# A change to a kernel

A Trainium2 kernel in raw Bass. Each change is traced through the code before it is run; then its result is given, and at the end why.

## The inputs

From the reference program:

~~~python
kernel_name = 'mk_metaformer_d2_conv_nhwc512_r4_d45907'
~~~

The reference program's inputs, by name, type and shape:

~~~text
x: float32 [8, 24, 24, 128]
L0_conv_wq_w: float32 [16, 128]
L0_conv_wq_b: float32 [16]
L0_conv_wk_w: float32 [16, 128]
L0_conv_wk_b: float32 [16]
L0_conv_wv_w: float32 [16, 128]
L0_conv_wv_b: float32 [16]
L0_conv_out_w: float32 [128, 16]
L0_conv_out_b: float32 [128]
L0_conv_w_bias_table: float32 [24, 24]
L0_ffn_router: float32 [128, 8]
L0_ffn_shared_gate: float32 [128, 64]
L0_ffn_shared_up: float32 [128, 64]
L0_ffn_shared_down: float32 [64, 128]
L0_ffn_W_gate: float32 [8, 128, 64]
L0_ffn_W_up: float32 [8, 128, 64]
L0_ffn_W_down: float32 [8, 64, 128]
L1_conv_Wq: float32 [128, 16]
L1_conv_Wk: float32 [128, 16]
L1_conv_Wv: float32 [128, 128]
L1_conv_gamma: float32 [1]
L1_ffn_switch_w: float32 [16, 128]
L1_ffn_switch_b: float32 [16]
L1_ffn_expert_w: float32 [16, 128, 128]
L1_ffn_expert_b: float32 [16, 128]
~~~

## The kernel

This version passes the check below. Parts that the changes do not touch are left out, as marked.

~~~python
from contextlib import ExitStack
import concourse.bass as bass
from concourse import mybir
F32 = mybir.dt.float32
F32R = mybir.dt.float32r
BF16 = mybir.dt.bfloat16
I32 = mybir.dt.int32
ALU = mybir.AluOpType
ACT = mybir.ActivationFunctionType
AX = mybir.AxisListType
B, S, C = 8, 24, 128
SS = S * S
N = B * SS
P = 128
NT = N // P
# ... lines 16 to 18 left out
E2, H2 = 8, 64
NB2 = E2 // 2 + 1
E1 = 16
CAP = int(1.2 * N / E1)
SR = P
SLOTS = E1 * 3 * SR
GT = 9
CH = 3 * P
HALF = SS // 2
NB_SS = -(-SS // P)
EPS_C, EPS_T = 1e-6, 1e-5
K_ID, K_TRI, K_ONE, K_DIAG, K_SEL, K_SGN, K_PRI, K_EB = 0, 128, 256, 384, 480, 992, 994, 1026
K_N = K_EB + 16
K_COLS = K_N + NT
class Steps:
    def __init__(self, eng, sem):
        self.eng, self.sem, self.base, self.n = eng, sem, 0, 0
    def did(self, ins):
        ins.then_inc(self.sem, 1)
        self.n += 1
    def wait(self):
        self.eng.wait_ge(self.sem, self.base + self.n)
    def enter(self, i, per):
        self.start, self.per = self.base + self.n, per
        self.base, self.n = self.start + i * per, 0
    def leave(self, trips):
        assert self.n == self.per, (self.n, self.per)
        self.base, self.n = self.start + trips * self.per, 0
def metaformer_kernel(nc, A, out):
    ctx = ExitStack()
    with ctx:
        def sb(name, shape, dt=F32):
            return ctx.enter_context(nc.sbuf_tensor(name, shape, dt))
        early, early_sems = ExitStack(), []
        def sem(name):
            early_sems.append(early.enter_context(nc.semaphore(name)))
            return early_sems[-1]
        def sems(name, n=2):
            return [sem(f"{name}{j}") for j in range(n)]
# ... lines 58 to 62 left out
        konst = sb("konst", [P, K_COLS])
        ident = konst[:, K_ID:K_ID + P]
# ... lines 65 to 67 left out
        sm_all = sb("sm", [P, NG, 6, GT])
        rstd_all = sb("rstd", [P, NG, GT])
        st, sm, rstd = ([a[:, g] for g in range(NG)] for a in (st_all, sm_all, rstd_all))
        xTf = [sb(f"xTf{p}", [P, CH]) for p in range(2)]
        wide0 = sb("wide0", [P, 2 * NB_SS * NB_SS * P])
        wide1 = sb("wide1", [P, N], F32R)
        wide2 = sb("wide2", [P, N], F32R)
        neg_half = sb("neg_half", [P, 13])
# ... lines 76 to 81 stand in the diff
            norm_moments(d, ins, n, p, rows, eps, var_ok, mean)
        def norm_moments(d, ins, n, p, rows, eps, var_ok, mean=0.5):
            moments(d, ins, st[p][:rows, 0:n, :], sm[p], n, rows, eps, var_ok, mean)
        def moments(d, ins, s, m, n, rows, eps, var_ok, mean):
            d.did(ins)
            d.wait()
            d.did(nc.vector.tensor_tensor(m[:rows, 1, :n], s[:, :, 1], s[:, :, 4], ALU.subtract))
            d.did(nc.vector.tensor_tensor(m[:rows, 0, :n], s[:, :, 1], s[:, :, 4], ALU.add))
            d.did(nc.vector.tensor_tensor(m[:rows, 2, :n], s[:, :, 2], s[:, :, 5], ALU.add))
            d.wait()
            d.did(nc.vector.tensor_tensor(m[:rows, 3, :n], m[:rows, 1, :n], m[:rows, 1, :n], ALU.mult))
            d.did(nc.vector.tensor_scalar(m[:rows, 4, :n], m[:rows, 0, :n], mean, None, ALU.mult))
            d.wait()
            d.did(nc.vector.scalar_tensor_tensor(m[:rows, 3, :n], m[:rows, 3, :n], C / 4.0, m[:rows, 2, :n],
                                                 ALU.mult, ALU.add))
            d.wait()
            nc.vector.tensor_scalar(m[:rows, 5, :n], m[:rows, 3, :n], 1.0 / C, eps,
                                    ALU.mult, ALU.add).then_inc(var_ok, 1)
# ... lines 100 to 103 left out
        def norm_apply(src, n, p, rows, xn_ok):
            for t in range(n):
                ins = nc.vector.tensor_scalar(xn[p][:rows, t, :], src[:, t, :], sm[p][:rows, 4, t:t + 1],
                                              rstd[p][:rows, t:t + 1], ALU.subtract, ALU.mult)
            ins.then_inc(xn_ok, 1)
        wkvq = sb("wkvq", [C, 3 * HID])
        bkvq = sb("bkvq", [G96, T96 * 3 * HID])
        wo = sb("wo", [33, C])
        tabT = sb("tabT", [G96, S])
        Wmix = sb("Wmix", [G96, G96])
        wcol = 2 * NB2 * P - P
# ... lines 115 to 121 stand in the diff
        gam = sb("gam", [P, 1])
        ew = sb("ew", [C, E1, C])
        eb = sb("eb", [P, E1, C])
        ebr = sb("ebr", [E1, C])
        W_QK, W_V = wcol, wcol + C
        ld = sem("ld")
        ld2 = sem("ld2")
        local = ExitStack()
        ctx.callback(local.close)
        def lsb(name, shape, dt=F32):
            return local.enter_context(nc.sbuf_tensor(name, shape, dt))
# ... lines 133 to 146 left out
        xa_in = sems("xa_in", B)
        xaT_ps, xaT_ok, var_ok, rstd_ok, kvq_ps, scl_ok, kvq_ok, wc_ps, wc_ok, cen = (
            sem(n) for n in "xaT_ps xaT_ok var_ok rstd_ok kvq_ps scl_ok kvq_ok wc_ps wc_ok cen".split())
        dve1, msk = sem("dve1"), sem("msk")
        wo0 = sem("wo0")
        ldi, ldw, ldb = sem("ldi"), sem("ldw"), sem("ldb")
        LOADS2 = 9
        ldt, ldk, ldo, ldr, lds = (sem(n) for n in "ldt ldk ldo ldr lds".split())
        with nc.Block() as block:
            @block.sync
            def _(sp):
                for b in range(B):
                    sp.dma_start(xall[:, T96 * b:T96 * (b + 1), :],
                                 A["x"][b].rearrange("(t r) w c -> (r w) t c", r=4)).then_inc(xa_in[b], 16)
                    if b == 0:
                        sp.dma_start(ident, A["konst"][:, K_ID:K_ID + P]).then_inc(ldi, 16)
                        sp.dma_start(wkvq[:], A["wkvq"]).then_inc(ldw, 16)
                    if b == 2:
                        sp.dma_start(bkvq[:], A["bkvq"].to_broadcast([G96, T96 * 3 * HID])).then_inc(ldb, 16)
                for k in range(4):
                    sp.dma_start(tabT[k * S:(k + 1) * S, :], A["tabT"]).then_inc(ldt, 16)
                sp.dma_start(konst[:, K_ID + P:], A["konst"][:, K_ID + P:]).then_inc(ldk, 16)
                sp.wait_ge(wo0, 1)
                sp.dma_start(wo[0:HID, :], A["woT"]).then_inc(ldo, 16)
                sp.dma_start(wo[32:33, :], A["ob"].rearrange("(o c) -> o c", o=1)).then_inc(ldo, 16)
                sp.dma_start(R[:], A["x"].rearrange("b h w c -> (b h w) c").rearrange(
                    "(t p) c -> p t c", p=P)).then_inc(ldr, 16)
                sp.dma_start(wstage[:], A["wstage"]).then_inc(lds, 16)
            @block.gpsimd
            def _(pool):
                nc.gpsimd.memset(wo[:], 0.0).then_inc(wo0, 1)
                nc.gpsimd.memset(neg_half[:], -0.5).then_inc(msk, 1)
                nc.gpsimd.memset(half1[:], -0.5).then_inc(msk, 1)
                nc.gpsimd.memset(wide0[0:33, 2 * SS:N], 1.0).then_inc(msk, 1)
                pool.wait_ge(msk, 3)
                def add_bias(b):
                    pool.wait_ge(scl_ok, b + 1)
                    nc.gpsimd.tensor_tensor(kvq[:, b], scaled[b % 2][:].rearrange("p (t d) -> p t d", t=T96),
                                            bkvq[:].rearrange("p (t d) -> p t d", t=T96), ALU.add).then_inc(kvq_ok, 1)
                for i in range(B // 2):
                    at = slice(2 * T96 * i, 2 * T96 * (i + 1))
                    pool.wait_ge(var_ok, i + 1)
                    nc.gpsimd.tensor_tensor(rstd1[:, at], sm1[:, 3, at], half1[:], ALU.pow).then_inc(rstd_ok, 1)
                    if i == 0:
                        pool.wait_ge(ldb, 16)
                    else:
                        add_bias(2 * i - 2)
                        add_bias(2 * i - 1)
                add_bias(B - 2)
                add_bias(B - 1)
            @block.vector
            def _(dve):
                d = Steps(dve, dve1)
                def variances(i):
# ... lines 201 to 205 left out
                    d.wait()
# ... lines 207 to 209 left out
                    d.wait()
                    d.did(nc.vector.tensor_tensor(sm1[:, 2, at], sm1[:, 0, at], sm1[:, 0, at], ALU.mult))
                    d.wait()
                    d.did(nc.vector.scalar_tensor_tensor(sm1[:, 2, at], sm1[:, 2, at], C / 4.0, sm1[:, 1, at],
                                                         ALU.mult, ALU.add))
                    d.wait()
                    nc.vector.tensor_scalar(sm1[:, 3, at], sm1[:, 2, at], 1.0 / C, EPS_C,
                                            ALU.mult, ALU.add).then_inc(var_ok, 1)
                def scale(b):
# ... lines 219 to 222 left out
                    nc.vector.tensor_tensor(scaled[b % 2][:].rearrange("p (t d) -> p t d", t=T96),
                                            bank[KB[b % 3]][:G96, :T96 * 3 * HID].rearrange("p (t d) -> p t d", t=T96),
                                            rstd1[:, T96 * b:T96 * (b + 1)].unsqueeze(2).to_broadcast([G96, T96, 3 * HID]),
                                            ALU.mult).then_inc(scl_ok, 1)
                dve.wait_ge(ldi, 16)
                nc.vector.tensor_scalar(centre[:], ident, -1.0 / C, None, ALU.add).then_inc(cen, 1)
# ... lines 229 to 239 left out
            def _(pe):
# ... lines 241 to 272 left out
            def _(act):
                def copy1(b):
                    act.wait_ge(xaT_ps, b + 1)
                    if b >= 2:
                        act.wait_ge(kvq_ps, b - 1)
                    nc.scalar.activation(xaT[b % 2].rearrange("c (h n) -> c h n", h=2),
                                         psum[b % 2][:].rearrange("c (h n) -> c h n", h=2)[:, :, :HALF],
                                         ACT.Copy).then_inc(xaT_ok, 1)
                copy1(0)
                act.wait_ge(wc_ps, 1)
                nc.scalar.activation(wc[:], bank[7][:, :3 * HID], ACT.Copy).then_inc(wc_ok, 1)
                for b in range(1, B):
                    copy1(b)
# ... lines 286 to 294 left out
        ksub, eks, ekvs, eqs, tab, wmix = (sem(n) for n in "ksub eks ekvs eqs tab wmix".split())
        mix_ps, qTs, y_ok, tok_ps, tok_ok, ones2 = (sem(n) for n in "mix_ps qTs y_ok tok_ps tok_ok ones2".split())
        y_in = sems("y_in")
        TOK = (6, 7, 0, 1)
        dve2 = sem("dve2")
        kv4 = kvq[:].rearrange("p b t (x d) -> p b t x d", x=3)
        split_h = sem("split_h")
        def btd(a):
            return a[:].rearrange("p b (t d) -> p b t d", t=T96)
        def half(a, h):
            return a[:, 4 * h:4 * h + 4].rearrange("p b (t d) -> p b t d", t=T96)
        var3, rs3, dve3, nm3 = (sem(n) for n in "var3 rs3 dve3 nm3".split())
        xn3 = sems("xn3")
        nmr3 = [lsb(f"nmr3_{g}", [P, GT]) for g in range(2)]
        with nc.Block() as block:
            @block.vector
            def _(dve):
# ... lines 312 to 320 left out
                d.wait()
                for h in range(2):
                    nc.vector.tensor_tensor(half(ek, h), kv4[:, 4 * h:4 * h + 4, :, 0, :],
                                            kx[:].unsqueeze(1).to_broadcast([G96, 4, T96, HID]),
                                            ALU.subtract).then_inc(ksub, 1)
# ... lines 326 to 329 left out
                nc.vector.tensor_tensor(Wmix[:].rearrange("p (k i) -> p k i", k=4),
                                        konst[:G96, K_DIAG:K_DIAG + G96].rearrange("p (k i) -> p k i", k=4),
                                        tabT[:].unsqueeze(1).to_broadcast([G96, 4, S]), ALU.mult).then_inc(wmix, 1)
                for h in range(2):
                    dve.wait_ge(eks, h + 1)
                    nc.vector.tensor_tensor(half(ekv, h), half(ek, h), kv4[:, 4 * h:4 * h + 4, :, 1, :],
                                            ALU.mult).then_inc(ekvs, 1)
                for h in range(2):
# ... lines 338 to 340 left out
                    d.wait()
                    d.did(nc.vector.reciprocal(m[:, 0], m[:, 1]))
                    d.wait()
                    nc.vector.tensor_tensor(y[h][:], bank[3 * h + 1][:TD, :CH], m[:, 0], ALU.mult).then_inc(y_ok, 1)
# ... lines 345 to 358 left out
            def _(act):
# ... lines 360 to 365 left out
                for h in range(2):
                    act.wait_ge(mix_ps, h + 1)
                    nc.scalar.activation(mt[:, 2 * h], bank[3 * h + 2][:TD, :CH], ACT.Copy).then_inc(qTs, 1)
                act.wait_ge(ones2, 1)
                for h in range(2):
# ... lines 371 to 376 left out
                    if h == 0:
                        act.wait_ge(lds, 16)
                        nc.scalar.activation(gu_w[0][:], wstage[:], ACT.Copy).then_inc(split_h, 1)
# ... lines 380 to 387 left out
            def _(pool):
                nc.gpsimd.memset(ytok[:, :2 * SS], 1.0).then_inc(ones2, 1)
                for g in range(NG):
                    pool.wait_ge(var3, g + 1)
                    norm_rstd(GT, g, P, rs3)
                    if g < 2:
                        pool.wait_ge(rs3, g + 1)
                        nc.gpsimd.tensor_tensor(nmr3[g][:], sm[g][:, 4, :], rstd[g][:], ALU.mult).then_inc(nm3, 1)
            @block.sync
            def _(sp):
                sp.dma_start(wd[:, 0:NB2 - 1, :], A["wd"].rearrange("(k p) c -> p k c", p=P)).then_inc(ld2, 16)
                sp.dma_start(wd[0:H2, NB2 - 1, :], A["wd_s"]).then_inc(ld2, 16)
                sp.dma_start(rt2[:], A["rt2"]).then_inc(ld2, 16)
                sp.wait_ge(ones2, 1)
                for h in range(2):
                    sp.wait_ge(y_ok, h + 1)
                    for t in range(0, T96, 2):
                        to = ytok[0:HID, :].rearrange("d (b t n) -> d b t n", b=B, t=T96)
                        sp.dma_start(to[:, 4 * h:4 * h + 4, t, :],
                                     y[h][t * HID:(t + 1) * HID, :].rearrange("d (b n) -> d b n", b=4)
                                     ).then_inc(y_in[h], 16)
                sp.dma_start(rt1[:], A["rt1"]).then_inc(ld2, 16)
                sp.dma_start(rb1[:], A["rb1"].rearrange("(o e) -> o e", o=1).to_broadcast([P, E1])).then_inc(ld2, 16)
                sp.dma_start(gam[:], A["gam"].rearrange("(o e) -> o e", o=1).to_broadcast([P, 1])).then_inc(ld2, 16)
                sp.dma_start(ew[:], A["ew"]).then_inc(ld2, 16)
                sp.dma_start(eb[:], A["eb"].rearrange("(o e) c -> o e c", o=1).to_broadcast([P, E1, C])).then_inc(ld2, 16)
                sp.dma_start(ebr[:], A["eb"]).then_inc(ld2, 16)
                sp.wait_ge(ld2, 16 * LOADS2)
            @block.tensor
            def _(pe):
# ... lines 418 to 442 left out
        var5, rs5, xn5, dve5, k0 = (late_sem(n) for n in "var5 rs5 xn5 dve5 k0".split())
# ... lines 444 to 447 left out
        lg2 = sb("lg2", [P, NT, E2])
        mx = [sb(f"mx{p}", [P, NB_SS - 1 + P]) for p in range(2)]
        pt_tiles = [wide0[:, p * NB_SS * NB_SS * P:(p + 1) * NB_SS * NB_SS * P].rearrange("j (k i) -> j k i", k=NB_SS)
                    for p in range(2)]
        nomax = sb("nomax", [33, SS])
        local = ExitStack()
        ctx.callback(local.close)
# ... lines 455 to 463 stand in the diff
        EARLY = TH // TB
        d8, ex8 = ([a[:, h * TH:(h + 1) * TH] for h in range(2)] for a in (
            lsb("d8", [P, NT, E2]), lsb("ex8", [P, NT, E2])))
        weights = lsb("weights", [P, NT, E2])
        w8 = [lsb(f"w8_{k}", [P, TH, E2]) for k in range(3)]
        col = [lsb(f"col{k}", [P, TH]) for k in range(2)]
        TOP2_STEPS = 15
        def wide(c):
            return c[:].unsqueeze(2).to_broadcast([P, TH, E2])
        def first_max(d, v, oh, tmp, m):
            pri = konst[:, K_PRI:K_PRI + E2].unsqueeze(1).to_broadcast([P, TH, E2])
            d.did(nc.vector.tensor_tensor(tmp[:], v, wide(m), ALU.is_equal))
            d.wait()
            d.did(nc.vector.tensor_tensor(tmp[:], tmp[:], pri, ALU.mult))
            d.wait()
            d.did(nc.vector.tensor_reduce(m[:], tmp[:], AX.X, ALU.max))
            d.wait()
            d.did(nc.vector.tensor_tensor(oh[:], tmp[:], wide(m), ALU.is_equal))
            d.wait()
        def choose(d, h):
            lg = lg2[:, h * TH:(h + 1) * TH, :]
            d.did(nc.vector.tensor_reduce(col[0][:], lg, AX.X, ALU.max))
            d.wait()
            nc.vector.tensor_tensor(d8[h], lg, wide(col[0]), ALU.subtract).then_inc(sl3, 1)
            first_max(d, lg, w8[0], w8[2], col[0])
            d.eng.wait_ge(sl3, h + 1)
            d.did(nc.vector.scalar_tensor_tensor(lg, w8[0][:], -1.0e30, d8[h], ALU.mult, ALU.add))
            d.wait()
            d.did(nc.vector.tensor_reduce(col[1][:], lg, AX.X, ALU.max))
            d.wait()
            first_max(d, lg, w8[1], w8[2], col[1])
            d.did(nc.vector.tensor_tensor(w8[0][:], w8[0][:], w8[1][:], ALU.add))
        def weigh(d, h):
            d.eng.wait_ge(ex3, h + 1)
            d.did(nc.vector.tensor_reduce(col[0][:], ex8[h], AX.X, ALU.add))
            d.wait()
            d.did(nc.vector.reciprocal(col[1][:], col[0][:]))
            d.did(nc.vector.tensor_tensor(w8[1][:], w8[0][:], ex8[h], ALU.mult))
# ... lines 502 to 513 stand in the diff
                    dve.wait_ge(rs3, g + 1)
                    dve.wait_ge(tr3, 3 * (g - 1))
                    for t in range(GT):
                        ins = nc.vector.tensor_scalar(xn[g % 2][:, t, :], R[:, GT * g + t, :], sm[g][:, 4, t:t + 1],
                                                      rstd[g][:, t:t + 1], ALU.subtract, ALU.mult)
                        if t % 3 == 2:
                            ins.then_inc(xn3[g % 2], 1)
                def low_halves3(g):
                    for u in range(3 * g, 3 * g + 3):
                        dve.wait_ge(xt3, u + 1)
                        at = slice(CH * u, CH * (u + 1))
                        nc.vector.tensor_tensor(xTL[:, at], bank[CB[u % 6]][:, :CH], xTH[:, at].bitcast(F32),
                                                ALU.subtract).then_inc(xl3, 1)
# ... lines 527 to 547 left out
            def _(act):
                for i in range(TRIPS3):
                    for u in range(6):
                        q, n = u % 2, 3 * i + u // 2
                        act.wait_ge(tr3, 6 * i + u + 1)
                        if n:
                            act.wait_ge(lm3[q], n)
                        nc.scalar.activation(xTf[q][:], bank[CB[u]][:, :CH], ACT.Copy)
                        nc.scalar.activation(xTH[:, slice(CH * (6 * i + u), CH * (6 * i + u + 1))], bank[CB[u]][:, :CH],
# ... lines 557 to 563 stand in the diff
                    q = u % 2
                    pe.wait_ge(xt3, 6 * i + u + 1)
                    if u % 3 == 0 and i:
                        pe.wait_ge(lg3[u // 3], i)
                    for t in range(3):
                        k = 3 * (u % 3) + t
                        last = nc.tensor.matmul(bank[2 + u // 3][:, k * E2:(k + 1) * E2], xTf[q][:, t * P:(t + 1) * P],
                                                rt2[:], start=True, stop=True)
                    last.then_inc(lm3[q], 1)
                for i in range(TRIPS3):
                    for u in range(6):
                        pe.wait_ge(xn3[u // 3], 3 * i + u % 3 + 1)
                        if i:
                            pe.wait_ge(xl3, u + 1)
                        for t in range(3):
                            last = nc.tensor.transpose(bank[CB[u]][:, t * P:(t + 1) * P],
                                                       xn[u // 3][:, 3 * (u % 3) + t, :], ident)
                        last.then_inc(tr3, 1)
                        if u:
                            logits(i, u - 1)
                    logits(i, 5)
        with nc.Block() as block:
            @block.vector
            def _(dve):
                d = Steps(dve, dve3b)
# ... lines 589 to 610 stand in the diff
                for b in range(NT // TB):
# ... lines 612 to 642 stand in the diff
                firsts += [(Q[q][:, SS:], 0.0) for q in range(3)]
                firsts += [(V[p][64:P, NB_SS - 1, :C], 0.0) for p in range(2)]
                firsts += [(V[p][:, :, C:C + 1], 1.0) for p in range(2)] + [(carry[:], 0.0)]
# ... lines 646 to 785 stand in the diff
                        for t in range(3 * (u % 3), 3 * (u % 3) + 3):
                            ins = nc.vector.bn_stats(st[g][:, t, :], R[:, GT * g + t, :])
                        if u % 3 == 2:
                            norm_moments(f, ins, GT, g, P, EPS_C, var5)
                    elif u < 9:
                        if u == 6:
                            dve.wait_ge(rs5, 1)
                        for t in range(3 * (u - 6), 3 * (u - 6) + 3):
                            ins = nc.vector.tensor_scalar(xn[0][:, t, :], R[:, t, :], sm[0][:, 4, t:t + 1],
                                                          rstd[0][:, t:t + 1], ALU.subtract, ALU.mult)
# ... lines 796 to 808 stand in the diff
        PT = pt_tiles
        PT_AT = [0, P - SS % P]
        hT, lT = wide1, wide2
        SPLIT = 5
        gidx = sb("gidx", [P, NT], I32)
        prob = sb("prob", [P, NT])
# ... lines 815 to 828 left out
        var6, rs6, xn6, t_ps, t_hi, t_lo, qk_ps, sh_ok, st_ok, qk_in = (
            late_sem(n) for n in "var6 rs6 xn6 t_ps t_hi t_lo qk_ps sh_ok st_ok qk_in".split())
        qk_in = [qk_in, late_sem("qk_in1")]
        no_max = late_sem("no_max")
        v_ps, v_ok, e_ps, mx_ok, mT, mH, mL, et_ps, pt_ok, pv, o_ok, k6 = (
            late_sem(n) for n in "v_ps v_ok e_ps mx_ok mT mH mL et_ps pt_ok pv o_ok k6".split())
        l_tr, l_xt, l_ps, lg_ok, d6, ex6, oh6, cnt6, cr6, sx6, rr5, r6 = (
            late_sem(n) for n in "l_tr l_xt l_ps lg_ok d6 ex6 oh6 cnt6 cr6 sx6 rr5 r6".split())
# ... lines 837 to 842 left out
        GROUP = ((0, 9), (9, 18), (18, 31), (31, 36))
        FIRST2 = GROUP[2][0]
        TAIL = ((18, 21), (21, 24), (24, 27), (27, 31), (31, 34), (34, 36))
# ... lines 846 to 876 left out
        xnT, trT, cpT, lcT, bsT = (late_sem(n) for n in "xnT trT cpT lcT bsT".split())
        in7, st7 = late_sems("in7", E1), late_sems("st7", NYE)
        tr7, xt7, ym7, ye7 = (late_sem(n) for n in "tr7 xt7 ym7 ye7".split())
        dw9, wt9, wc9, q9, s9, b9 = (late_sem(n) for n in "dw9 wt9 wc9 q9 s9 b9".split())
# ... lines 881 to 885 left out
        def halves(ap, rows=P):
# ... lines 887 to 895 left out
        def ahead(n):
            g, chunks = ((n + 3) // 2, (0, 1)) if n % 2 else ((n + 2) // 2, (2,))
            return (g, chunks) if 0 <= g < NG else (None, ())
# ... lines 899 to 914 left out
        def tail_xT(c):
            first, end = TAIL[c]
# ... lines 917 to 921 left out
        with nc.Block() as block:
            @block.gpsimd
            def _(pool):
# ... lines 925 to 942 left out
                def rstd6(g):
# ... lines 944 to 947 left out
                    nc.gpsimd.tensor_tensor(nmr[p][:], sm[p][:, 4, :], rstd[p][:], ALU.mult).then_inc(rs6, 1)
                def rstd_tail(g):
# ... lines 950 to 953 left out
                    nc.gpsimd.tensor_tensor(nmrT[:, at], smT[g - 2][:, 4, :], rstdT[:, at], ALU.mult).then_inc(rs6, 1)
# ... lines 955 to 965 left out
                for t in range(GT * ROUTED):
                    nc.gpsimd.indirect_dma_start(
                        fetched[t // GT][:, t % GT, :], None, slots,
                        bass.IndirectOffsetOnAxis(gidx[:, t:t + 1], 0)).then_inc(ga8[t // 3], 16)
            @block.sync
            def _(sp):
# ... lines 972 to 989 left out
                def put_dense(first, end, done):
                    sp.wait_ge(d8o, done)
                    sp.dma_start(out_t[:, first:end, :], R[:, first:end, :]).then_inc(o8, 16)
# ... lines 993 to 1005 left out
            def _(dve):
# ... lines 1007 to 1020 left out
                def stack(n):
# ... lines 1022 to 1024 left out
                    nc.vector.scalar_tensor_tensor(
                        sQK[n % 2][:].rearrange("r (h n) -> r h n", h=2), halves(psum[2]), konst[:, K_SGN + 1:K_SGN + 2],
                        sH[n % 2][:].bitcast(F32).rearrange("r (h n) -> r h n", h=2),
                        ALU.mult, ALU.subtract).then_inc(st_ok, 1)
                def low_row(n):
                    dve.wait_ge(mH, n + 1)
                    nc.vector.tensor_tensor(K[n % 3][96:97, :SS], psum[1][0:1, :SS], K[n % 3][64:65, :SS].bitcast(F32),
                                            ALU.subtract).then_inc(mL, 1)
                def attended(n, ks):
                    blocks = i_blocks(n)
                    dve.wait_ge(pv, NB_SS * n + ks[-1] + 1)
                    for k in ks:
                        _, m, _, lo = blocks[k]
# ... lines 1038 to 1040 left out
                    o_step.wait()
                    for k in ks:
                        _, m, tile, lo = blocks[k]
                        o = bank[6 + k // 3][lo:lo + m, k % 3 * (C + 1):k % 3 * (C + 1) + C]
                        at = R[lo:lo + m, tile, :]
                        nc.vector.scalar_tensor_tensor(at, o, rs[n % 2][lo:lo + m, k:k + 1], at,
                                                       ALU.mult, ALU.add).then_inc(o_ok, 1)
                def low_halves(n):
                    g, chunks = ahead(n)
                    for c in chunks:
                        dve.wait_ge(t_hi, 3 * g + c + 1)
                        at = slice(g * GN + c * CH, g * GN + (c + 1) * CH)
                        nc.vector.tensor_tensor(lT[:, at], bank[4 + c % 2][:, :CH], hT[:, at].bitcast(F32),
                                                ALU.subtract).then_inc(t_lo, 1)
                def add_bias(g, c):
                    dve.wait_ge(l_ps, 3 * g + c + 1)
                    nc.vector.tensor_tensor(lg[g % 2][:, 3 * c:3 * c + 3, :],
                                            l_bank(g, c)[:, CH:CH + 3 * E1].rearrange("p (t e) -> p t e", e=E1),
                                            rb1[:].unsqueeze(1).to_broadcast([P, 3, E1]), ALU.add).then_inc(lg_ok, 1)
                def add_bias_tail(g):
                    n = group_size(g)
                    dve.wait_ge(lcT, (4, 6)[g - 2])
                    nc.vector.tensor_tensor(route("lg", g), bank[4][:, :n * E1].rearrange("p (t e) -> p t e", e=E1),
                                            rb1[:].unsqueeze(1).to_broadcast([P, n, E1]), ALU.add).then_inc(bsT, 1)
                def route_max(g):
# ... lines 1066 to 1071 left out
                    r.wait()
# ... lines 1073 to 1206 left out
                def moments_tail(g, ins):
                    first, end = GROUP[g]
# ... lines 1209 to 1305 left out
            def _(act):
# ... lines 1307 to 1370 left out
                def normalise_tail(c):
                    first, end = TAIL[c]
# ... lines 1373 to 1377 left out
                def copy_tail(c):
                    first, end = TAIL[c]
# ... lines 1380 to 1420 left out
            def _(pe):
# ... lines 1422 to 1540 left out
                def transposes_tail(c):
# ... lines 1542 to 1544 left out
                    first, end = TAIL[c]
# ... lines 1546 to 1548 left out
                def logits_tail(c):
                    pe.wait_ge(cpT, c + 1)
                    first, end = TAIL[c]
# ... lines 1552 to 1676 left out
def constants():
# ... lines 1678 to 1687 left out
    high = np.where(row < 64, row < 32, row % 32 < 16)
# ... lines 1689 to 1731 left out
~~~

## The check

Each version is built for the chip and then run in the instruction-level simulator with its race detector on. The run must end, and the outputs must be finite and agree with the reference within bounds. A version can fail by a data race, a semaphore race, a deadlock, NaN or inf, wrong values, a read of memory that it has not written, or a refusal by the build. The simulator fills memory that was never written with NaN and refuses most reads of bytes that still belong to an earlier tile.

## Change 1, to the kernel above

~~~diff
--- before.py
+++ after.py
@@ -76,6 +76,7 @@
         psum = [ctx.enter_context(nc.psum_tensor(f"ps{j}", [P, 1024], F32)) for j in range(4)]
         bank = [psum[j // 2][:, (j % 2) * 512:(j % 2) * 512 + 512] for j in range(8)]
         slots = nc.dram_tensor("slots", [2 * SLOTS + N, C], F32, kind="Internal").ap()
+        combine_w = nc.dram_tensor("combine_w", [E2, N], F32, kind="Internal").ap()
         def norm_stats(d, src, n, p, rows, eps, var_ok, mean=0.5):
             for t in range(n):
                 ins = nc.vector.bn_stats(st[p][:rows, t, :], src[:, t, :])
@@ -115,7 +116,7 @@
         wstage = sb("wstage", [C, wcol + 2 * C])
         gu_w = [sb(f"gu_w{h}", [C, wcol + 2 * C], F32R) for h in range(2)]
         wd = sb("wd", [P, NB2, C])
-        sel = sb("sel", [P, E2 // 2 * P], F32R)
+        wdH, wdL = (sb(n, [P, NB2, C], F32R) for n in ("wdH", "wdL"))
         rt2 = sb("rt2", [C, E2])
         rt1 = sb("rt1", [C, E1])
         rb1 = sb("rb1", [P, E1])
@@ -455,9 +456,10 @@
         xTH, xTL = wide1, wide2
         lm3, lg3 = sems("lm3"), sems("lg3")
         tr3, xt3, xl3 = (sem(n) for n in "tr3 xt3 xl3".split())
-        dve3b, ex3, spl3, cps3, cH3, cL3, cz3, sl3, wz3 = (
-            sem(n) for n in "dve3b ex3 spl3 cps3 cH3 cL3 cz3 sl3 wz3".split())
-        cT = lsb("cT", [P, N], F32R)
+        dve3b, ex3, spl3, cps3, cH3, wdh, sl3, wz3 = (
+            sem(n) for n in "dve3b ex3 spl3 cps3 cH3 wdh sl3 wz3".split())
+        cs, cin = sems("cs"), sems("cin")
+        cT = lsb("cT", [E2, N])
         CB = [0, 1, 4, 5, 6, 7]
         TB = 4
         TH = NT // 2
@@ -502,12 +504,17 @@
             d.wait()
             nc.vector.tensor_tensor(weights[:, h * TH:(h + 1) * TH], w8[1][:], wide(col[1]),
                                     ALU.mult).then_inc(spl3, 1)
+        cB = [pt_tiles[0][:, 0:E2 // 2, 0:CH], pt_tiles[1][:, 0:E2 // 2, P:P + CH]]
+        def spread(sp, c):
+            at = slice(CH * c, CH * (c + 1))
+            by_half = combine_w[:, at].rearrange("(k two) n -> two k n", two=2)
+            for half in range(2):
+                sp.dma_start(cB[c % 2][H2 * half:H2 * (half + 1)],
+                             by_half[half:half + 1].to_broadcast([H2, E2 // 2, CH])).then_inc(cin[c % 2], 16)
         with nc.Block() as block:
             @block.gpsimd
             def _(pool):
                 nc.gpsimd.memset(wd[H2:P, NB2 - 1, :], 0.0).then_inc(wz3, 1)
-                pool.wait_ge(wz3, 1)
-                nc.gpsimd.memset(cT[:].bitcast(F32), 0.0).then_inc(cz3, 1)
             @block.vector
             def _(dve):
                 def apply(g):
@@ -557,7 +564,6 @@
                                              ACT.Copy).then_inc(xt3, 1)
                 act.wait_ge(sl3, 1)
                 nc.scalar.activation(ex8[0], d8[0], ACT.Exp).then_inc(ex3, 1)
-                nc.scalar.activation(sel[:], konst[:, K_SEL:K_SEL + E2 * H2], ACT.Copy)
             @block.tensor
             def _(pe):
                 def logits(i, u):
@@ -589,22 +595,29 @@
                 d.n = TOP2_STEPS
                 choose(d, 1)
                 weigh(d, 1)
-                for b in range(NT // TB):
-                    dve.wait_ge(cH3, b + 1)
-                    at = slice(b * TB * P, (b + 1) * TB * P)
-                    nc.vector.tensor_tensor(cT[32:32 + E2, at], bank[b % 8][:E2, :], cT[0:E2, at].bitcast(F32),
-                                            ALU.subtract).then_inc(cL3, 1)
+            @block.sync
+            def _(sp):
+                for j, (first, end) in enumerate(((0, EARLY), (EARLY, NT // TB))):
+                    at = slice(first * TB * P, end * TB * P)
+                    sp.wait_ge(cH3, end)
+                    sp.dma_start(combine_w[:, at], cT[:, at]).then_inc(cs[j], 16)
+                    if j == 0:
+                        sp.wait_ge(cs[0], 16)
+                        for c in range(2):
+                            spread(sp, c)
+                sp.wait_ge(cs[1], 16)
             @block.scalar
             def _(act):
                 def high_weights(first, end):
                     for b in range(first, end):
                         act.wait_ge(cps3, b + 1)
-                        nc.scalar.activation(cT[0:E2, b * TB * P:(b + 1) * TB * P], bank[b % 8][:E2, :],
+                        nc.scalar.activation(cT[:, b * TB * P:(b + 1) * TB * P], bank[b % 8][:E2, :],
                                              ACT.Copy).then_inc(cH3, 1)
-                act.wait_ge(cz3, 1)
                 high_weights(0, EARLY)
                 act.wait_ge(sl3, 2)
                 nc.scalar.activation(ex8[1], d8[1], ACT.Exp).then_inc(ex3, 1)
+                act.wait_ge(wz3, 1)
+                nc.scalar.activation(wdH[:], wd[:], ACT.Copy).then_inc(wdh, 1)
                 high_weights(EARLY, NT // TB)
             @block.tensor
             def _(pe):
@@ -612,31 +625,36 @@
                     if b == EARLY:
                         pe.wait_ge(spl3, 2)
                     if b >= 8:
-                        pe.wait_ge(cL3, b - 7)
+                        pe.wait_ge(cH3, b - 7)
                     for t in range(TB):
                         last = nc.tensor.transpose(bank[b % 8][:E2, t * P:(t + 1) * P], weights[:, b * TB + t, :], ident)
                     last.then_inc(cps3, 1)
-        s4 = [lsb(f"s4_{q}", [P, CH]) for q in range(2)]
+        s4 = [wstage[:, q * CH:(q + 1) * CH] for q in range(2)]
         t4 = [lsb(f"t4_{q}", [P, CH]) for q in range(2)]
-        h4 = [lsb(f"h4_{q}", [P, CH]) for q in range(2)]
-        y4 = [lsb(f"y4_{p}", [P, CH]) for p in range(2)]
-        g_ps, u_ps, s_ok, h_ok, dn, yS, zt = (sems(n) for n in "g_ps u_ps s_ok h_ok dn yS zt".split())
-        cb_ps, t_ok, R_ok = sem("cb_ps"), sem("t_ok"), sem("R_ok")
+        hH = [lsb(f"hH{q}", [P, CH], F32R) for q in range(3)]
+        hL = [lsb(f"hL{q}", [P, CH], F32R) for q in range(3)]
+        y4 = [xTf[p][:] for p in range(2)]
+        g_ps, u_ps, s_ok, t_ok, h_ok, hh_ok, hl_ok, dn, yS, zt, R_ok, wdl = (
+            sem(n) for n in "g_ps u_ps s_ok t_ok h_ok hh_ok hl_ok dn yS zt R_ok wdl".split())
         zrow = lsb("zrow", [P, 12, C])
         z4, zf4 = sem("z4"), sem("zf4")
         ZFILLS = SLOTS // (SR * 12) + NT // 12
-        TRIPS = N // CH // 2
-        UB = 2 * NB2
-        UPT = 2 * (NB2 - 1)
-        UPS = NB2 - 1
-        def use(i, u):
-            return u % 2, NB2 * i + u // 2
-        def rows(k):
-            return P if k < NB2 - 1 else H2
+        CHUNKS = N // CH
+        UNITS = CHUNKS * NB2
+        LAG = 3
+        def shared(u):
+            return u % NB2 == NB2 - 1
+        def pair(u):
+            return (NB2 - 1) * (u // NB2) + u % NB2
+        def pair_unit(v):
+            return v // (NB2 - 1) * NB2 + v % (NB2 - 1)
+        def held(u):
+            return bank[u % 2][0:H2, :CH] if shared(u) else bank[2 + pair(u) % 3][:, :CH]
+        def rows(u):
+            return H2 if shared(u) else P
         with nc.Block() as block:
             @block.gpsimd
             def _(pool):
-                nc.gpsimd.memset(zrow[:], 0.0).then_inc(z4, 1)
                 z = Steps(pool, k0)
                 firsts = [(K[q][:], 0.0) for q in range(3)] + [(Q[q][64:97, :], 0.0) for q in range(3)]
                 firsts += [(Q[q][r:r + 1, :], -1.0) for q in range(3) for r in (64, 96)]
@@ -646,140 +664,141 @@
                 firsts += [(mx[p][:], 0.0) for p in range(2)] + [(nomax[:], 0.0)]
                 firsts += [(pt_tiles[p][64:P, NB_SS - 1, :], 0.0) for p in range(2)]
                 firsts += [(pt_tiles[0][:, :, SS:], 0.0), (pt_tiles[1][:, :, :P - SS % P], 0.0)]
-                for ap, value in firsts:
-                    z.did(nc.gpsimd.memset(ap.bitcast(F32), value))
-                    z.wait()
+                for u in range(UNITS):
+                    if shared(u):
+                        continue
+                    v, c = pair(u), u // NB2
+                    pool.wait_ge(cin[c % 2], 32 * (c // 2 + 1))
+                    pool.wait_ge(s_ok, u + 1)
+                    if v >= 2:
+                        pool.wait_ge(h_ok, pair_unit(v - 2) + 1)
+                    nc.gpsimd.tensor_tensor(t4[v % 2][:], cB[c % 2][:, u % NB2, :], s4[u % 2], ALU.mult).then_inc(t_ok, 1)
+                    if v == 8:
+                        nc.gpsimd.memset(zrow[:], 0.0).then_inc(z4, 1)
+                    elif v > 8 and v - 9 < len(firsts):
+                        ap, value = firsts[v - 9]
+                        pool.wait_ge(t_ok, v + 1)
+                        z.did(nc.gpsimd.memset(ap.bitcast(F32), value))
+                        z.wait()
+                assert len(firsts) <= 39
+                z.wait()
                 for g in range(BEFORE):
                     pool.wait_ge(var5, g + 1)
                     norm_rstd(GT, g, P, rs5)
             @block.sync
             def _(sp):
+                for c in range(2, 4):
+                    sp.wait_ge(t_ok, (NB2 - 1) * (c - 1))
+                    spread(sp, c)
                 sp.wait_ge(z4, 1)
-                for k in range(SLOTS // (SR * 12)):
-                    sp.dma_start(slots[k * SR * 12:(k + 1) * SR * 12, :].rearrange("(p t) c -> p t c", t=12),
-                                 zrow[:SR]).then_inc(zf4, 16)
-                for k in range(NT // 12):
-                    first = SLOTS + k * P * 12
-                    sp.dma_start(slots[first:first + P * 12, :].rearrange("(p t) c -> p t c", t=12),
-                                 zrow[:]).then_inc(zf4, 16)
+                for c in range(4, CHUNKS):
+                    sp.wait_ge(t_ok, (NB2 - 1) * (c - 1))
+                    spread(sp, c)
+                    for k in range(4 * (c - 4), min(4 * (c - 3), SLOTS // (SR * 12))):
+                        sp.dma_start(slots[k * SR * 12:(k + 1) * SR * 12, :].rearrange("(p t) c -> p t c", t=12),
+                                     zrow[:SR]).then_inc(zf4, 16)
+                    if c - 8 in range(NT // 12):
+                        first = SLOTS + (c - 8) * P * 12
+                        sp.dma_start(slots[first:first + P * 12, :].rearrange("(p t) c -> p t c", t=12),
+                                     zrow[:]).then_inc(zf4, 16)
                 sp.wait_ge(zf4, 16 * ZFILLS)
             @block.tensor
             def _(pe):
-                def tokens(i, u):
-                    return bass.ds(CH * (2 * i + u // NB2), CH)
-                def product3(o, w, at, emptied=None):
+                def product3(o, w, at):
                     nc.tensor.matmul(o, gu_w[0][:, w], xTH[:, at], start=True, stop=False)
                     nc.tensor.matmul(o, gu_w[0][:, w], xTL[:, at], start=False, stop=False)
-                    if emptied is not None:
-                        pe.wait_ge(t_ok, emptied)
                     return nc.tensor.matmul(o, gu_w[1][:, w], xTH[:, at], start=False, stop=True)
-                def feed(i, u):
-                    q, n = use(i, u)
-                    k = u % NB2
-                    pe.wait_ge(s_ok[q], n)
-                    if any(v % NB2 == NB2 - 1 for v in (u - 2, u + UB - 2)):
-                        pe.wait_ge(h_ok[q], n)
-                    emptied = UPT * i + (NB2 - 1) * (u // NB2) + k if k < NB2 - 1 else None
-                    product3(bank[q][:, :CH], slice(2 * k * P, (2 * k + 1) * P), tokens(i, u), emptied
-                             ).then_inc(g_ps[q], 1)
-                    if k < NB2 - 1:
-                        nc.tensor.matmul(bank[4][:, :CH], sel[:, k * P:(k + 1) * P], cT[:, tokens(i, u)],
-                                         start=True, stop=True).then_inc(cb_ps, 1)
-                        pe.wait_ge(h_ok[q], n)
-                        product3(bank[2 + q][:, :CH], slice((2 * k + 1) * P, (2 * k + 2) * P),
-                                 tokens(i, u)).then_inc(u_ps[q], 1)
-                def down(i, u):
-                    q, n = use(i, u)
-                    k, p = u % NB2, u // NB2
-                    if k == 0:
-                        pe.wait_ge(yS[p], i)
-                    pe.wait_ge(h_ok[q], n + 1)
-                    nc.tensor.matmul(bank[5 + p][:, :CH], wd[:, k, :], h4[q][:],
-                                     start=k == 0, stop=k == NB2 - 1).then_inc(dn[q], 1)
-                def back(i, p):
-                    pe.wait_ge(yS[p], i + 1)
-                    if p == 0:
-                        pe.wait_ge(R_ok, 2 * i)
-                    else:
-                        pe.wait_ge(R_ok, 2 * i + 1)
+                def feed(u):
+                    c, k = divmod(u, NB2)
+                    tokens = slice(CH * c, CH * (c + 1))
+                    if u >= 2:
+                        pe.wait_ge(s_ok, u - 1)
+                        if shared(u - 2):
+                            pe.wait_ge(hl_ok, u - 1)
+                    product3(bank[u % 2][:, :CH], slice(2 * k * P, (2 * k + 1) * P), tokens).then_inc(g_ps, 1)
+                    if not shared(u):
+                        v = pair(u)
+                        if v >= 3:
+                            pe.wait_ge(hl_ok, pair_unit(v - 3) + 1)
+                        product3(bank[2 + v % 3][:, :CH], slice((2 * k + 1) * P, (2 * k + 2) * P), tokens).then_inc(u_ps, 1)
+                def down(u):
+                    c, k = divmod(u, NB2)
+                    o, q = bank[5 + c % 2][:, :CH], u % 3
+                    if k == 0 and c >= 2:
+                        pe.wait_ge(yS, c - 1)
+                    if u == 0:
+                        pe.wait_ge(wdl, 1)
+                    pe.wait_ge(hh_ok, u + 1)
+                    nc.tensor.matmul(o, wdH[:, k, :], hH[q][:], start=k == 0, stop=False)
+                    nc.tensor.matmul(o, wdL[:, k, :], hH[q][:], start=False, stop=False)
+                    pe.wait_ge(hl_ok, u + 1)
+                    nc.tensor.matmul(o, wdH[:, k, :], hL[q][:], start=False, stop=k == NB2 - 1).then_inc(dn, 1)
+                def back(c):
+                    pe.wait_ge(yS, c + 1)
+                    if c:
+                        pe.wait_ge(R_ok, c)
                     for t in range(3):
-                        last = nc.tensor.transpose(bank[7][:, t * P:(t + 1) * P], y4[p][:, t * P:(t + 1) * P], ident)
-                    last.then_inc(zt[p], 1)
-                def trip(i, first, final):
-                    for u in range(UB):
-                        if u + 1 < UB:
-                            feed(i, u + 1)
-                        elif not final:
-                            feed(i + 1, 0)
-                        down(i, u)
-                        if u == 1 and not first:
-                            back(i - 1, 1)
-                        if u == NB2 + 1:
-                            back(i, 0)
+                        last = nc.tensor.transpose(bank[7][:, t * P:(t + 1) * P], y4[c % 2][:, t * P:(t + 1) * P], ident)
+                    last.then_inc(zt, 1)
                 pe.wait_ge(wz3, 1)
-                feed(0, 0)
-                trip(0, True, False)
-                with pe.Fori(1, TRIPS - 1) as i:
-                    trip(i, False, False)
-                trip(TRIPS - 1, False, True)
-                back(TRIPS - 1, 1)
+                for u in range(UNITS + LAG):
+                    if u < UNITS:
+                        feed(u)
+                    if u >= LAG:
+                        down(u - LAG)
+                    c, k = divmod(u - LAG - 1, NB2)
+                    if k == 0 and c >= 1:
+                        back(c - 1)
+                back(CHUNKS - 1)
             @block.scalar
             def _(act):
-                def silu(i, u):
-                    q, n = use(i, u)
-                    r = rows(u % NB2)
-                    act.wait_ge(g_ps[q], n + 1)
-                    act.wait_ge(h_ok[q], n)
-                    nc.scalar.activation(s4[q][:r], bank[q][:r, :CH], ACT.Silu).then_inc(s_ok[q], 1)
-                def trip(i, final):
-                    for u in range(UB):
-                        if u + 1 < UB:
-                            silu(i, u + 1)
-                        elif not final:
-                            silu(i + 1, 0)
-                        if u % NB2 == NB2 - 1:
-                            p = u // NB2
-                            q, n = use(i, u)
-                            act.wait_ge(dn[q], n + 1)
-                            act.wait_ge(zt[p], i)
-                            nc.scalar.activation(y4[p][:], bank[5 + p][:, :CH], ACT.Copy).then_inc(yS[p], 1)
-                silu(0, 0)
-                trip(0, False)
-                with act.Fori(1, TRIPS - 1) as i:
-                    trip(i, False)
-                trip(TRIPS - 1, True)
+                def silu(u):
+                    act.wait_ge(g_ps, u + 1)
+                    if u >= 2:
+                        if shared(u - 2):
+                            act.wait_ge(h_ok, u - 1)
+                        else:
+                            act.wait_ge(t_ok, pair(u - 2) + 1)
+                    r = rows(u)
+                    nc.scalar.activation(s4[u % 2][:r], bank[u % 2][:r, :CH], ACT.Silu).then_inc(s_ok, 1)
+                def high(u):
+                    act.wait_ge(h_ok, u + 1)
+                    if u >= 3:
+                        act.wait_ge(dn, u - 2)
+                    nc.scalar.activation(hH[u % 3][:rows(u)], held(u), ACT.Copy).then_inc(hh_ok, 1)
+                def channels(c):
+                    act.wait_ge(dn, NB2 * (c + 1))
+                    if c >= 2:
+                        act.wait_ge(zt, c - 1)
+                    nc.scalar.activation(y4[c % 2], bank[5 + c % 2][:, :CH], ACT.Copy).then_inc(yS, 1)
+                silu(0)
+                for u in range(UNITS + LAG + 1):
+                    if u + 1 < UNITS:
+                        silu(u + 1)
+                    if u < UNITS:
+                        high(u)
+                    c, k = divmod(u - LAG + 1, NB2)
+                    if k == 0 and c >= 1:
+                        channels(c - 1)
             @block.vector
             def _(dve):
-                d = Steps(dve, t_ok)
-                def residual(i, p):
-                    dve.wait_ge(zt[p], i + 1)
-                    at = bass.ds(6 * i + 3 * p, 3)
+                def hidden(u):
+                    if shared(u):
+                        dve.wait_ge(s_ok, u + 1)
+                        nc.vector.tensor_tensor(held(u), bank[u % 2][H2:P, :CH], s4[u % 2][:H2], ALU.mult).then_inc(h_ok, 1)
+                    else:
+                        dve.wait_ge(u_ps, pair(u) + 1)
+                        dve.wait_ge(t_ok, pair(u) + 1)
+                        nc.vector.tensor_tensor(held(u), held(u), t4[pair(u) % 2][:], ALU.mult).then_inc(h_ok, 1)
+                def low(u):
+                    dve.wait_ge(hh_ok, u + 1)
+                    r = rows(u)
+                    nc.vector.tensor_tensor(hL[u % 3][:r], held(u), hH[u % 3][:r].bitcast(F32), ALU.subtract).then_inc(hl_ok, 1)
+                def residual(c):
+                    dve.wait_ge(zt, c + 1)
+                    at = slice(3 * c, 3 * c + 3)
                     nc.vector.tensor_tensor(R[:, at, :], R[:, at, :], bank[7][:, :CH].rearrange("p (t c) -> p t c", c=C),
                                             ALU.add).then_inc(R_ok, 1)
-                def trip(i, first, final):
-                    for u in range(UB):
-                        q, n = use(i, u)
-                        k = u % NB2
-                        r = rows(k)
-                        dve.wait_ge(s_ok[q], n + 1)
-                        if k < NB2 - 1:
-                            dve.wait_ge(cb_ps, UPT * i + (NB2 - 1) * (u // NB2) + k + 1)
-                            d.did(nc.vector.tensor_tensor(t4[q][:], bank[4][:, :CH], s4[q][:], ALU.mult))
-                            d.wait()
-                            dve.wait_ge(u_ps[q], UPS * i + sum(v % 2 == q and v % NB2 < NB2 - 1 for v in range(u + 1)))
-                            dve.wait_ge(dn[q], n)
-                            nc.vector.tensor_tensor(h4[q][:], bank[2 + q][:, :CH], t4[q][:],
-                                                    ALU.mult).then_inc(h_ok[q], 1)
-                        else:
-                            dve.wait_ge(dn[q], n)
-                            nc.vector.tensor_tensor(h4[q][:r], bank[q][r:2 * r, :CH], s4[q][:r],
-                                                    ALU.mult).then_inc(h_ok[q], 1)
-                        if u == 2 and not first:
-                            residual(i - 1, 1)
-                        if u == NB2 + 2:
-                            residual(i, 0)
-                        if final:
-                            ahead(u)
                 def ahead(u):
                     if u < 6:
                         g = u // 3
@@ -796,13 +815,21 @@
                         if u == 8:
                             ins.then_inc(xn5, 1)
                 f = Steps(dve, dve5)
-                trip(0, True, False)
-                with dve.Fori(1, TRIPS - 1) as i:
-                    d.enter(i - 1, UPT)
-                    trip(i, False, False)
-                d.leave(TRIPS - 2)
-                trip(TRIPS - 1, False, True)
-                residual(TRIPS - 1, 1)
+                dve.wait_ge(wdh, 1)
+                nc.vector.tensor_tensor(wdL[:], wd[:], wdH[:].bitcast(F32), ALU.subtract).then_inc(wdl, 1)
+                for u in range(UNITS + LAG + 2):
+                    if u < UNITS:
+                        hidden(u)
+                    if 1 <= u <= UNITS:
+                        low(u - 1)
+                    c, k = divmod(u - LAG - 2, NB2)
+                    if k == 0 and c >= 1:
+                        residual(c - 1)
+                    if UNITS - 2 * NB2 <= u < UNITS:
+                        if u == UNITS - 2 * NB2:
+                            dve.wait_ge(R_ok, CHUNKS // 2)
+                        ahead(u - UNITS + 2 * NB2)
+                residual(CHUNKS - 1)
         local.close()
         GN = GT * P
         JB = [(k * P, min(P, SS - k * P)) for k in range(NB_SS)]
~~~

### Trace

1. Hunks in order.
- Adds DRAM `combine_w` [8, 4608].
- `sel` (2048 B per partition) goes; `wdH`, `wdL` come (2560 B each).
- Semaphores `cL3`, `cz3` go; `wdh`, `cs`, `cin` come. `cT` becomes [8, N] F32.
- Adds `cB` views of `wide0` and `spread`; the zeroing of `cT` goes.
- The `sel` copy on ScalarE goes.
- Block 3b: the low-half subtraction goes, a sync program stores `cT` and spreads chunks 0 and 1, ScalarE makes `wdH`.
- PE waits `cH3` in place of `cL3`. `s4` moves into `wstage`, `y4` into `xTf`, `hH`/`hL` have three slots each, and new counters arrive.
- Block 4 is unrolled on all engines: GpSimd multiplies the weight by silu, memsets are interleaved, and fills are spread over chunks. Banks: gate 0/1, up 2-4, down 5/6, transpose 7.
- The DVE tail calls `ahead` on the last ten units.

2. Constants: N=4608, CH=384, CHUNKS=12, NB2=5, UNITS=60, EARLY=18//4=4, NT//TB=9. Per partition the lasting growth is 5120-2048=3072 B. The block-local set drops six 1536 B tiles and gains six. The total cannot be formed from the printed lines. Semaphores: 9 become 12 and 17 become 12, so the count falls.

3. Is `combine_w` written before it is read? The sync engine waits `cH3` at 4, stores columns 0:2048, waits `cs[0]` at 16, then spreads columns 0:768. The second store waits `cH3` at 9, and `cs[1]` is awaited before the block ends. Chunk 2 and later are read in the next block. The full 16 is the completion signal that the Trainium skill (DMA: Bandwidth & Descriptors) asks for between dependent DMAs. Closed.

4. Block 3b cycle check. ScalarE copies batches 0-3, waits `sl3` 2, does Exp, waits `wz3` (memset from the earlier block), copies `wd`, then batches 4-8. PE batch 4 waits `spl3` 2, whose Exp precedes the later copies. PE batch 8 waits `cH3` 1, which is batch 0's copy and frees bank 0. No cycle. `wd` rows 64: of slice 4 are zero by memset; the rest was loaded before `LOADS2` was met.

5. Shapes in `spread`: `by_half` is [2, 4, 384] with expert 2k+half; one half is broadcast to [64, 4, 384], the shape of `cB[c % 2][64h:64h+64]`. Partitions stay in dim 0 of the destination. Only the source repeats, which is allowed.

6. Does `cB` meet the memsets in `wide0`? Each `pt_tiles` view is [128, 5, 640]. `cB[0]` is k 0:4, columns 0:384; `cB[1]` is k 0:4, columns 128:512. The memsets touch k=4, columns 576:640 of view 0, and columns 0:64 of view 1. All bytes are disjoint, although the strided ranges interleave.

7. Reuse of `cB`: `spread(c)` waits `t_ok` at 4(c-1). For c=2 that is 4, all four products of chunk 0; for c=11 it is 40, chunks 0-9. Each product waited for `cin[c % 2]` at 32(c//2+1), so the previous pair had fully landed before new increments can start. Two DMAs share one semaphore, but the wait is for both in full. Final count is 6*32=192 each. Closed.

8. The `s4` slots. `silu(u)` waits `t_ok` at pair(u-2)+1, or `h_ok` at u-1 when u-2 is shared. For u=6, unit 4 is shared, so `h_ok` 5, which is hidden(4). `t4[v % 2]` waits `h_ok` for pair v-2: v=4 (u=5) waits for unit 2, count 3. Closed. As for `wstage`, its last printed reader is the `gu_w[0]` copy in block 2. The line making `gu_w[1]` is left out.

9. Gate banks. `feed(u)` waits `s_ok` u-1. For u=6, `hl_ok` 5 is also awaited, covering hidden, high and low of unit 4 in bank 0 rows 0:64. Shared hidden waits `s_ok` before DVE touches the bank ScalarE read. Up banks: v=3 (u=3) waits `hl_ok` 1; v=47 (u=58) waits unit 55, `hl_ok` 56. DVE, then ScalarE, then DVE pass through `h_ok` and `hh_ok`. No bank is touched by two engines at once.

10. Operands. Each hidden and low instruction has exactly one PSUM input and writes 4-byte elements. GpSimd's product takes only `cB`, `s4` and `t4`, all in SBUF. Both `hH` and `hL` are produced as F32R by ScalarE and DVE.

11. Three-slot rotation. `high(u)` waits `dn` u-2, so down(u-3) has read both `hH` and `hL`; low follows through `hh_ok`. Does the shared unit read unwritten rows 64:128? Unit 4 uses slot 1, filled in full by unit 1; generally unit 5c+4 follows 5c+1 in its slot. Stale finite rows meet zero rows of `wdH`, and of `wdL` as 0-0. Closed. The three down products accumulate in bank 5+c%2, started once at k=0 after `yS` c-1.

12. Cycle check in block 4. ScalarE at trip u runs silu(u+1) before high(u). silu(u+1) needs feed(u+1), which follows down(u-3) on PE; that needs low(u-3), from DVE trip u-2. When u-1 is shared, feed(u+1) needs low(u-1), which needs high(u-1) from the ScalarE trip before and hidden(u), whose silu(u) is also earlier. No return edge.

13. Outputs. channels(c) comes at u=5c+7: channels(0) at 7, channels(11) at 62, inside range(64). back(c-1) comes at 5c+4: back(10) at 59, back(11) after the loop. residual(c-1) comes at 5c+5: residual(10) at 60, residual(11) after. `y4` waits `zt` c-1; bank 7 waits `R_ok` c. All twelve chunks are added once. residual(0) at trip 10 waits back(0) at PE trip 9, whose channels(0) is ScalarE trip 7. Clear.

14. The tail. `ahead(0)` at u=50 waits `R_ok` 6; tiles 0:18 belong to chunks 0-5, and residual(8) has just been issued, so the wait is met. `ahead(6)` at u=56 waits `rs5` 1, which GpSimd gives only after v=47. Can v=47 finish? It needs `s_ok` 59 and `h_ok` 57. hidden(56) and low(55) precede `ahead(6)` in the same trip. feed(58) needs `hl_ok` 56, met. silu(58) needs `t_ok` 46, from v=45, and stands before high(57) on ScalarE. PE down(54) needs `hl_ok` 55, met. So v=47 and then the first rstd complete. Closed, tight as it is.

15. GpSimd memsets: `firsts` has 27 entries (3+3+6+3+2+2+1+2+1+2+2), below 39, and v-9 runs 0 to 38. Each waits its own step and `z.wait()` follows. `zrow` is set at v=8, in chunk 2, whose spread precedes the sync engine's `z4` wait. Fills: four at c=4, one each at c=8, 9, 10, total seven equals ZFILLS. The definitions of `K`, `Q` and `V` are left out.

16. Weighing: no wait lacks a producer, and no overwrite lacks an ordered reader. Residual risks are the 3072 B growth, lines left out, and interleaved `wide0` ranges. The riskiest new access is the DMA refill of `cB`, closed by `sp.wait_ge(t_ok, (NB2 - 1) * (c - 1))`. The forecast is that it passes.

Verdict before the run: it passes the check (chance of passing: 83 in 100).

### Result

The version passed the check. It also gave the right result on a Trainium2 chip.

## Why change 1 passed

A near version failed with a data race:

~~~text
RaceCondition: Serialization hazard (Pool instruction with Q7 core 4 writing SBUF partitions 64-79 then Pool instruction with Q7 core 0 writing SBUF partitions 64-79): the earlier instruction is Pool instruction #46 and engine Pool is only synchronized with Pool instructions through #45 when the current instruction issues; two Q7 cores both reading, or both writing, the same 16 SBUF partitions at the same time can corrupt data and hang the Pool engine (seen on trn2 hardware). Make the Pool engine wait for the earlier instruction's completion before it issues the current one.
Earlier instruction:
[cut]
~~~

From that version to this one:

~~~diff
--- before.py
+++ after.py
@@ -678,6 +678,7 @@
                     elif v > 8 and v - 9 < len(firsts):
                         ap, value = firsts[v - 9]
+                        pool.wait_ge(t_ok, v + 1)
+                        z.did(nc.gpsimd.memset(ap.bitcast(F32), value))
                         z.wait()
-                        z.did(nc.gpsimd.memset(ap.bitcast(F32), value))
                 assert len(firsts) <= 39
                 z.wait()
@@ -780,5 +781,4 @@
                     if k == 0 and c >= 1:
                         channels(c - 1)
-                channels(CHUNKS - 1)
             @block.vector
             def _(dve):
~~~

The risky place is the GpSimd loop of block 4, where products on all 128 partitions alternate with memsets from `firsts`, some of which start at partition 64 (`Q[q][64:97, :]`, `V[p][64:P, ...]`, `pt_tiles[p][64:P, ...]`). By the settled counting of Q7 cores from the operand's start, core 4 writes partitions 64-79 in a product and core 0 writes them in such a memset. The message gives the rule: Pool must wait for the earlier instruction before another core writes the same 16 partitions, even if the bytes differ.

`pool.wait_ge(t_ok, v + 1)` makes the product complete before the memset issues. `z.wait()` after `z.did(...)` makes the memset complete before the next product.

The near version lacked the first wait and put `z.wait()` before the memset. That covered only the earlier memset, which fits "only synchronized with Pool instructions through #45". Instruction #46 is then likely the product of the same trip, and the core 0 writer likely the first memset starting at 64, `Q[q][64:97, :]` at v=12. The message's pair is cut, so both are inferred. The `zrow` memset at v=8 starts at partition 0 like the products, so cores keep their own partitions there.

The trace in hindsight. The forecast was right. The recounts hold: 27 entries in `firsts`, 7 fills, 192 on each `cin`, `channels(11)` at trip 62, and `h_ok` 57 with `s_ok` 59 for v=47. Steps 7, 9 and 12 to 14 closed reuse, banks and cycles.

The trace missed the deciding hazard. Step 15 covers the memsets' own `z.wait()`, but never quotes `pool.wait_ge(t_ok, v + 1)` or compares start partitions with the products. Step 6 settles only that bytes are disjoint, which does not settle Q7 core overlap.

Steps 2, 8 and 15 left open the space total, the `gu_w[1]` line and the definitions of `K`, `Q` and `V`; the passing run settles these for the build and simulator, and the chip result was right.

To carry over. When memsets are interleaved with other Pool compute instructions, compare the start partitions of neighbours. Where they differ and the 16-partition groups overlap, check for a completion wait in both directions, even if the bytes are disjoint.
